# The instruction between the waits and the indirect gathers on the GpSimd queue, in the expert and combine phases

A Trainium2 kernel in raw Bass, reviewed for correctness before it was run.

## The reference

~~~python
import numpy as np
import jax
import jax.numpy as jnp
def _softmax(x, axis=-1):
    return jax.nn.softmax(x, axis=axis)
def _gelu(x):
    return jax.nn.gelu(x, approximate=True)
def _silu(x):
    return jax.nn.silu(x)
def _sigmoid(x):
    return jax.nn.sigmoid(x)
def _layernorm(x, axis=-1, eps=1e-05):
    m = jnp.mean(x, axis=axis, keepdims=True)
    v = jnp.var(x, axis=axis, keepdims=True)
    return (x - m) / jnp.sqrt(v + eps)
def _scatter_add(tgt, idx, src, axis=0):
    return tgt.at[idx].add(src)
def _segment_sum(src, seg, n):
    return jax.ops.segment_sum(src, seg, n)
kernel_name = 'mk_seq_preln_d1_jaxref_r4_1a1d56'
def setup_inputs(seed: int=0):
    np.random.seed(seed)
    _w = jnp.asarray
    def _L0_attn_setup():
        import jax, jax.numpy as jnp
        import numpy as np
        D_MODEL = 512
        D_INNER = 1024
        D_STATE = 16
        DT_RANK = 128
        D_CONV = 4
        EPS = 1e-05
        def _rmsnorm(x, w):
            return x * jax.lax.rsqrt(jnp.mean(jnp.square(x), axis=-1, keepdims=True) + EPS) * w
        def _depthwise_causal_conv(x, conv_w, conv_b):
            k = conv_w[:, None, :]
            y = jax.lax.conv_general_dilated(x, k, window_strides=(1,), padding=((D_CONV - 1, 0),), dimension_numbers=('NWC', 'WIO', 'NWC'), feature_group_count=D_INNER)
            return y + conv_b
        def _selective_scan(u, delta, A, B, C, D):
            deltaA = jnp.exp(jnp.einsum('bld,dn->bldn', delta, A))
            deltaBu = jnp.einsum('bld,bln,bld->bldn', delta, B, u)
            dA = jnp.moveaxis(deltaA, 1, 0)
            dBu = jnp.moveaxis(deltaBu, 1, 0)
            Ct = jnp.moveaxis(C, 1, 0)
            b, l, d = u.shape
            n = A.shape[1]
            def step(h, inputs):
                dA_t, dBu_t, C_t = inputs
                h = h * dA_t + dBu_t
                y = jnp.einsum('bdn,bn->bd', h, C_t)
                return (h, y)
            h0 = jnp.zeros((b, d, n), u.dtype)
            _, ys = jax.lax.scan(step, h0, (dA, dBu, Ct))
            y = jnp.moveaxis(ys, 0, 1)
            return y + u * D
        key = jax.random.key(seed)
        ks = jax.random.split(key, 10)
        b, l = (1, 256)
        s = 0.02
        x = jax.random.normal(ks[0], (b, l, D_MODEL), jnp.float32)
        w_norm = jnp.ones((D_MODEL,), jnp.float32)
        W_in = jax.random.normal(ks[1], (D_MODEL, 2 * D_INNER), jnp.float32) * s
        conv_w = jax.random.normal(ks[2], (D_CONV, D_INNER), jnp.float32) * 0.3
        conv_b = jnp.zeros((D_INNER,), jnp.float32)
        W_xp = jax.random.normal(ks[3], (D_INNER, DT_RANK + 2 * D_STATE), jnp.float32) * s
        W_dt = jax.random.normal(ks[4], (DT_RANK, D_INNER), jnp.float32) * s
        b_dt = jnp.full((D_INNER,), -4.0, jnp.float32)
        A_log = jnp.log(jnp.tile(jnp.arange(1, D_STATE + 1, dtype=jnp.float32), (D_INNER, 1)))
        D = jnp.ones((D_INNER,), jnp.float32)
        W_out = jax.random.normal(ks[5], (D_INNER, D_MODEL), jnp.float32) * s
        return dict(x=x, w_norm=w_norm, W_in=W_in, conv_w=conv_w, conv_b=conv_b, W_xp=W_xp, W_dt=W_dt, b_dt=b_dt, A_log=A_log, D=D, W_out=W_out)
    _L0_attn_in = _L0_attn_setup()
    def _L0_ffn_setup():
        import jax, jax.numpy as jnp
        import numpy as np
        from jax import lax
        H = 512
        I = 256
        E = 32
        K = 4
        SH_I = 512
        EPS = 1e-06
        def _rmsnorm(x, w, eps=EPS):
            var = jnp.mean(jnp.square(x.astype(jnp.float32)), axis=-1, keepdims=True)
            return (x * lax.rsqrt(var + eps)).astype(x.dtype) * w
        key = jax.random.key(seed)
        ks = jax.random.split(key, 8)
        s = lambda d: 1.0 / np.sqrt(d)
        return {'x': jax.random.normal(ks[0], (2, 512, H), jnp.float32), 'norm_w': jnp.ones((H,), jnp.float32), 'router_w': jax.random.normal(ks[1], (E, H), jnp.float32) * s(H), 'w1': jax.random.normal(ks[2], (E, H, 2 * I), jnp.float32) * s(H), 'w2': jax.random.normal(ks[3], (E, I, H), jnp.float32) * s(I), 'sg': jax.random.normal(ks[4], (H, SH_I), jnp.float32) * s(H), 'su': jax.random.normal(ks[5], (H, SH_I), jnp.float32) * s(H), 'sd': jax.random.normal(ks[6], (SH_I, H), jnp.float32) * s(SH_I)}
    _L0_ffn_in = _L0_ffn_setup()
    _d = {'L0_attn_x': _L0_attn_in['x'], 'L0_attn_w_norm': _L0_attn_in['w_norm'], 'L0_attn_W_in': _L0_attn_in['W_in'], 'L0_attn_conv_w': _L0_attn_in['conv_w'], 'L0_attn_conv_b': _L0_attn_in['conv_b'], 'L0_attn_W_xp': _L0_attn_in['W_xp'], 'L0_attn_W_dt': _L0_attn_in['W_dt'], 'L0_attn_b_dt': _L0_attn_in['b_dt'], 'L0_attn_A_log': _L0_attn_in['A_log'], 'L0_attn_D': _L0_attn_in['D'], 'L0_attn_W_out': _L0_attn_in['W_out'], 'L0_ffn_norm_w': _L0_ffn_in['norm_w'], 'L0_ffn_router_w': _L0_ffn_in['router_w'], 'L0_ffn_w1': _L0_ffn_in['w1'], 'L0_ffn_w2': _L0_ffn_in['w2'], 'L0_ffn_sg': _L0_ffn_in['sg'], 'L0_ffn_su': _L0_ffn_in['su'], 'L0_ffn_sd': _L0_ffn_in['sd']}
    _x0 = _d['L0_attn_x']
    _d['L0_attn_x'] = jax.random.normal(jax.random.fold_in(jax.random.key(seed), 1), (2, 1024, 512), dtype=_x0.dtype)
    del _x0
    return _d
def reference(L0_attn_x, L0_attn_w_norm, L0_attn_W_in, L0_attn_conv_w, L0_attn_conv_b, L0_attn_W_xp, L0_attn_W_dt, L0_attn_b_dt, L0_attn_A_log, L0_attn_D, L0_attn_W_out, L0_ffn_norm_w, L0_ffn_router_w, L0_ffn_w1, L0_ffn_w2, L0_ffn_sg, L0_ffn_su, L0_ffn_sd):
    def _L0_attn_ref(x, w_norm, W_in, conv_w, conv_b, W_xp, W_dt, b_dt, A_log, D, W_out):
        import jax, jax.numpy as jnp
        import numpy as np
        D_MODEL = 512
        D_INNER = 1024
        D_STATE = 16
        DT_RANK = 128
        D_CONV = 4
        EPS = 1e-05
        def _rmsnorm(x, w):
            return x * jax.lax.rsqrt(jnp.mean(jnp.square(x), axis=-1, keepdims=True) + EPS) * w
        def _depthwise_causal_conv(x, conv_w, conv_b):
            k = conv_w[:, None, :]
            y = jax.lax.conv_general_dilated(x, k, window_strides=(1,), padding=((D_CONV - 1, 0),), dimension_numbers=('NWC', 'WIO', 'NWC'), feature_group_count=D_INNER)
            return y + conv_b
        def _selective_scan(u, delta, A, B, C, D):
            deltaA = jnp.exp(jnp.einsum('bld,dn->bldn', delta, A))
            deltaBu = jnp.einsum('bld,bln,bld->bldn', delta, B, u)
            dA = jnp.moveaxis(deltaA, 1, 0)
            dBu = jnp.moveaxis(deltaBu, 1, 0)
            Ct = jnp.moveaxis(C, 1, 0)
            b, l, d = u.shape
            n = A.shape[1]
            def step(h, inputs):
                dA_t, dBu_t, C_t = inputs
                h = h * dA_t + dBu_t
                y = jnp.einsum('bdn,bn->bd', h, C_t)
                return (h, y)
            h0 = jnp.zeros((b, d, n), u.dtype)
            _, ys = jax.lax.scan(step, h0, (dA, dBu, Ct))
            y = jnp.moveaxis(ys, 0, 1)
            return y + u * D
        xn = _rmsnorm(x, w_norm)
        xz = xn @ W_in
        xs, res = jnp.split(xz, 2, axis=-1)
        xs = _depthwise_causal_conv(xs, conv_w, conv_b)
        xs = jax.nn.silu(xs)
        A = -jnp.exp(A_log)
        xdbc = xs @ W_xp
        dt_r = xdbc[..., :DT_RANK]
        B = xdbc[..., DT_RANK:DT_RANK + D_STATE]
        C = xdbc[..., DT_RANK + D_STATE:]
        delta = jax.nn.softplus(dt_r @ W_dt + b_dt)
        y = _selective_scan(xs, delta, A, B, C, D)
        y = y * jax.nn.silu(res)
        out = y @ W_out + x
        return out
    def _L0_ffn_ref(x, norm_w, router_w, w1, w2, sg, su, sd):
        import jax, jax.numpy as jnp
        import numpy as np
        from jax import lax
        H = 512
        I = 256
        E = 32
        K = 4
        SH_I = 512
        EPS = 1e-06
        def _rmsnorm(x, w, eps=EPS):
            var = jnp.mean(jnp.square(x.astype(jnp.float32)), axis=-1, keepdims=True)
            return (x * lax.rsqrt(var + eps)).astype(x.dtype) * w
        B, S, _ = x.shape
        residual = x
        h = _rmsnorm(x, norm_w)
        flat = h.reshape(-1, H)
        T = flat.shape[0]
        logits = flat.astype(jnp.float32) @ router_w.T
        scores = jax.nn.softmax(logits, axis=-1)
        topk_w, topk_ids = lax.top_k(scores, K)
        topk_w = topk_w / jnp.sum(topk_w, axis=-1, keepdims=True)
        ids = topk_ids.reshape(-1)
        sort_idx = jnp.argsort(ids)
        tok_idx = sort_idx // K
        xs = jnp.take(flat, tok_idx, axis=0)
        group_sizes = jnp.bincount(ids, length=E).astype(jnp.int32)
        gu = lax.ragged_dot(xs, w1, group_sizes)
        g, u = jnp.split(gu, 2, axis=-1)
        act = jax.nn.silu(g) * u
        ys = lax.ragged_dot(act, w2, group_sizes)
        y = jnp.zeros((T * K, H), ys.dtype).at[sort_idx].set(ys)
        routed = jnp.sum(y.reshape(T, K, H) * topk_w[..., None].astype(ys.dtype), axis=1)
        shared = jax.nn.silu(flat @ sg) * (flat @ su) @ sd
        out = residual + (routed + shared).reshape(B, S, H)
        return out
    x = L0_attn_x
    x = x + _L0_attn_ref(_layernorm(x, axis=-1), L0_attn_w_norm, L0_attn_W_in, L0_attn_conv_w, L0_attn_conv_b, L0_attn_W_xp, L0_attn_W_dt, L0_attn_b_dt, L0_attn_A_log, L0_attn_D, L0_attn_W_out)
    x = x + _L0_ffn_ref(_layernorm(x, axis=-1), L0_ffn_norm_w, L0_ffn_router_w, L0_ffn_w1, L0_ffn_w2, L0_ffn_sg, L0_ffn_su, L0_ffn_sd)
    return x
_drawn_inputs = setup_inputs
def setup_inputs(seed=0):
    import zlib
    import numpy as np
    out = dict(_drawn_inputs(seed))
    spreads = {'L0_attn_w_norm': (1.0, 0.2),
     'L0_attn_conv_b': (0.0, 0.1),
     'L0_attn_b_dt': (-4.0, 0.2),
     'L0_attn_D': (1.0, 0.2),
     'L0_ffn_norm_w': (1.0, 0.2)}
    factors = {}
    for name, (base, spread) in spreads.items():
        noise = np.random.default_rng([zlib.crc32(name.encode()), seed]).standard_normal(out[name].shape)
        drawn = base * np.exp(spread * noise) if base else spread * noise
        out[name] = jnp.asarray(drawn.astype(out[name].dtype))
    for name, factor in factors.items():
        out[name] = (out[name] * factor).astype(out[name].dtype)
    return out
~~~

## The kernel before

This version passed the check below.

Parts that the change does not touch are left out, as marked.

~~~python
from contextlib import ExitStack
import numpy as np
import concourse.bass as bass
from concourse import mybir
ALU = mybir.AluOpType
ACT = mybir.ActivationFunctionType
AX = mybir.AxisListType
F32 = mybir.dt.float32
I32 = mybir.dt.int32
U32 = mybir.dt.uint32
P = 128
NB, LEN, DM = 2, 1024, 512
T = NB * LEN
TT = T // P
DI, NS, DR, KW = 1024, 16, 128, 4
KC = DM // P
DC = DI // P
SEG = 512
HALVES = LEN // SEG
ST = SEG // P
Q = 4
NQ = NS // Q
E, FI, TOPK = 32, 256, 4
FC = FI // P
SH = 512
NT = T * TOPK // P + E
RING = 4
EPS_LN, EPS_RMS_A, EPS_RMS_F = 1e-5, 1e-5, 1e-6
# ... lines 29 to 38 left out
def constants(nc, c, ctx, dram):
    sb = lambda name, shape, dt=F32: ctx.enter_context(nc.sbuf_tensor(name, shape, dt))
    c.ident, c.ones, c.tri = sb("ident", [P, P]), sb("ones", [P, P]), sb("tri", [P, P])
    made = ctx.enter_context(nc.semaphore("const_made"))
    with nc.Block() as block:
        @block.gpsimd
        def _(eng):
            eng.memset(c.ident[:], 0.0).then_inc(made, 1)
            eng.memset(c.ones[:], 1.0).then_inc(made, 1)
            eng.wait_ge(made, 2)
            eng.affine_select(out=c.ident[:], in_=c.ident[:], compare_op=ALU.not_equal, fill=1.0, base=0,
                              pattern=[[-1, P]], channel_multiplier=1).then_inc(made, 1)
            eng.affine_select(out=c.tri[:], in_=c.ones[:], compare_op=ALU.is_gt, fill=0.0, base=0,
                              pattern=[[1, P]], channel_multiplier=-1).then_inc(made, 1)
            eng.wait_ge(made, 4)
def mamba(nc, c, dram):
    ctx = ExitStack()
    with ctx:
        def sb(name, shape, dt=F32):
            return ctx.enter_context(nc.sbuf_tensor(name, shape, dt))
        def sem(name):
            return ctx.enter_context(nc.semaphore(name))
        bank = [ctx.enter_context(nc.psum_tensor(f"bank{i}", [P, SEG], F32)) for i in range(8)]
# ... lines 62 to 95 left out
        S = {n: sem("m_" + n) for n in names}
# ... lines 97 to 102 left out
        NW = 16 * len(loads)
        DVE_LINKS, ACT_LINKS = 2 * ST + 1 + DC * (KW + 1), 2
# ... lines 105 to 114 left out
        with nc.Block() as block:
# ... lines 116 to 154 left out
            def _(eng):
# ... lines 156 to 163 left out
                def segment(b, th, s):
# ... lines 165 to 204 left out
                    def prep_b(d, u):
# ... lines 206 to 208 left out
                        eng.wait_ge(S["pe_hold"], g * 2 + 2)
                        eng.activation(spdu[:, u, :], spdu[:, u, :], ACT.Ln, bias=c.ones[:, 0:1])\
                            .then_inc(S["sp_ready"], 1)
                    def prep_c(d, u):
# ... lines 213 to 237 left out
            def _(eng):
# ... lines 239 to 245 left out
                eng.wait_ge(S["aneg_ready"], 1)
                eng.tensor_scalar(a_neg[:], a_neg[:], -1.0, None, ALU.mult).then_inc(S["aneg_ready"], 1)
                def segment(b, th, s):
                    ch = Chain(eng, S["dve_chain"], s * DVE_LINKS)
# ... lines 250 to 259 left out
                    for i in range(ST):
                        eng.tensor_scalar(xl[:, i, :], xin[:, i, :], mv[:, i, 0:1], rstd[:, i:i + 1],
                                          ALU.subtract, ALU.mult).then_inc(S["xl_ready"], 1)
                    eng.wait_ge(S["ssq_ready"], (s + 1) * ST)
                    eng.tensor_scalar(ms[:], ssq[:], 1.0 / DM, EPS_RMS_A, ALU.mult, ALU.add).then_inc(S["ms_ready"], 1)
                    eng.wait_ge(S["rrms_ready"], s + 1)
                    eng.wait_ge(S["xr_ready"], (s + 1) * ST)
                    for i in range(ST):
                        eng.scalar_tensor_tensor(xl[:, i, :], xl[:, i, :], rrms[:, i:i + 1], norm_w[:],
                                                 ALU.mult, ALU.mult).then_inc(S["xn_ready"], 1)
                    for d in range(DC):
                        x = xraw[:, d % 2, :]
# ... lines 272 to 279 left out
                        ch.add(eng.tensor_scalar(y, x[:, KW - 1:], conv_w[:, d, KW - 1:KW], conv_b[:, d:d + 1],
                                                 ALU.mult, ALU.add))
                        for k in range(KW - 2, -1, -1):
                            ch.settle()
                            ins = eng.scalar_tensor_tensor(y, x[:, k:k + SEG], conv_w[:, d, k:k + 1], y, ALU.mult, ALU.add)
                            if k:
                                ch.add(ins)
# ... lines 287 to 289 left out
                    def prep(d, u):
# ... lines 291 to 295 left out
                        eng.tensor_tensor(spdu[:, u, :], delta[:, u, :], xs[:, bass.ds(d, 1), :].rearrange("p a t -> p (a t)"),
                                          ALU.mult).then_inc(S["du_ready"], 1)
                    def gating(d, u):
                        g = s * DC + d
                        x = xs[:, bass.ds(d, 1), :].rearrange("p a t -> p (a t)")
                        eng.wait_ge(S["y_summed"], g * NQ + (NQ + 2))
                        eng.scalar_tensor_tensor(gate[:], x, d_skip[:, bass.ds(d, 1)], bank[4 + u][:],
                                                 ALU.mult, ALU.add).then_inc(S["gated"], 1)
                        eng.wait_ge(S["gated"], g + 1 + 2)
                        eng.wait_ge(S["z_evac"], g + 1 + 1)
                        eng.tensor_tensor(x, gate[:], zs[:, u, :], ALU.mult).then_inc(S["yg_ready"], 1)
                    prep(0, 0)
                    def chunk(d, u, first, last):
                        g = s * DC + d
                        for q in range(NQ):
                            G = g * NQ + q
# ... lines 312 to 316 left out
                            eng.tensor_tensor(h[:, q % 2], spdu[:, u, :].unsqueeze(1).to_broadcast([P, Q, SEG]),
                                              b_rep[:, Q * q:Q * q + Q, :], ALU.mult).then_inc(S["bquad_used"], 1)
                            eng.wait_ge(S["bquad_used"], G + (1 + DC * NQ))
                            for j in range(Q):
                                eng.wait_ge(S["da_ready"], g * NS + (q * Q + j + 1))
                                init = 0.0 if th == 0 else state[:, bass.ds(d * NS + (q * Q + j), 1)]
                                eng.tensor_tensor_scan(h[:, q % 2, j, :], bank[j][:], h[:, q % 2, j, :], init,
                                                       ALU.mult, ALU.add).then_inc(S["scan_done"], 1)
                            if not first and q == 1:
                                gating(d - 1, 1 - u)
# ... lines 327 to 337 left out
            def _(eng):
                eng.sem_inc(S["cmul_done"], DC * NQ)
                def segment(b, th, s):
# ... lines 341 to 343 left out
                    def chunk(d, u, first, last):
                        g = s * DC + d
                        for q in range(NQ):
                            G = g * NQ + q
# ... lines 348 to 350 left out
                            eng.wait_ge(S["y_summed"], G + 1)
                            ins = eng.tensor_tensor(hc[:, q % 2], h[:, q % 2], c_rep[:, Q * q:Q * q + Q, :], ALU.mult)
                            if th == 0:
                                ins = eng.tensor_copy(state[:, bass.ds(d * NS + q * Q, Q)], h[:, q % 2, :, SEG - 1])
# ... lines 355 to 358 left out
            def _(eng):
# ... lines 360 to 362 left out
                def segment(b, th, s):
# ... lines 364 to 396 left out
                    def chunk(d, u, first, last):
# ... lines 398 to 401 left out
                        for q in range(NQ):
                            G = g * NQ + q
# ... lines 404 to 424 left out
def tokens(nc, c, dram):
    ctx = ExitStack()
    with ctx:
        def sb(name, shape, dt=F32):
            return ctx.enter_context(nc.sbuf_tensor(name, shape, dt))
        bank = [ctx.enter_context(nc.psum_tensor(f"tbank{i}", [P, 512], F32)) for i in range(8)]
# ... lines 431 to 447 left out
        S = {n: ctx.enter_context(nc.semaphore("t_" + n)) for n in names}
        loads = [(norm_w[:], bcast(dram.norm_w, [P, DM])), (w_r[:], dram.router_w), (w_g[:], dram.sg),
                 (w_u[:], dram.su), (w_d[:], dram.sd)]
        NG = TT // ST
        DVE_LINKS = 2 * ST + 1
# ... lines 453 to 458 left out
        with nc.Block() as block:
# ... lines 460 to 519 left out
            def _(eng):
# ... lines 521 to 524 left out
                def norm(g):
# ... lines 526 to 536 left out
                    for i in range(ST):
                        eng.tensor_scalar(xl[:, i, :], x1[:, i, :], mv[:, i, 0:1], rstd[:, i:i + 1],
                                          ALU.subtract, ALU.mult).then_inc(S["xl_ready"], 1)
                    eng.wait_ge(S["ssq_ready"], g * ST + ST)
                    eng.tensor_scalar(ms[:], ssq[:], 1.0 / DM, EPS_RMS_F, ALU.mult, ALU.add).then_inc(S["ms_ready"], 1)
                    eng.wait_ge(S["rrms_ready"], g + 1)
                    eng.wait_ge(S["tp_done"], g * ST + 0) if not isinstance(g, int) else None
                    eng.wait_ge(c.flat_stored, g * 16) if not isinstance(g, int) else None
                    for i in range(ST):
                        eng.scalar_tensor_tensor(flat[:, i, :], xl[:, i, :], rrms[:, i:i + 1], norm_w[:],
                                                 ALU.mult, ALU.mult).then_inc(S["flat_ready"], 1)
                    assert ch.n == DVE_LINKS, ch.n
                def work(g):
                    def mult(i):
                        eng.wait_ge(S["silu_done"], g * ST + (i + 1))
                        eng.wait_ge(S["at_done"], g * ST + (i + 1))
                        eng.tensor_tensor(act[:, i % 2], gs[:, i % 2], bank[4 + 2 * (i % 2)][:], ALU.mult)\
                            .then_inc(S["act_ready"], 1)
                    def add(i):
# ... lines 556 to 558 left out
                        eng.tensor_tensor(b, b, bank[i % 2][:], ALU.add).then_inc(S["sd_added"], 1)
                    mult(0), mult(1), add(0), mult(2), add(1), mult(3), add(2)
                    eng.wait_ge(S["logits_done"], g + 1)
                    eng.tensor_scalar(c.logits[:, bass.ds(g * ST, ST), :], bank[2][:, 0:ST * E].rearrange("p (t e) -> p t e", t=ST),
# ... lines 563 to 616 left out
def routing(nc, c, dram):
    ctx = ExitStack()
    with ctx:
        def sb(name, shape, dt=F32):
            return ctx.enter_context(nc.sbuf_tensor(name, shape, dt))
        rank_ps = ctx.enter_context(nc.psum_tensor("rank_ps", [P, TT * E], F32))
        count_ps = ctx.enter_context(nc.psum_tensor("count_ps", [P, 512], F32))
        list_ps = ctx.enter_context(nc.psum_tensor("list_ps", [P, 512], F32))
# ... lines 625 to 633 left out
        NM = T // P
# ... lines 635 to 645 left out
        S = {n: ctx.enter_context(nc.semaphore("r_" + n)) for n in names}
        with nc.Block() as block:
# ... lines 648 to 657 left out
            def _(eng):
# ... lines 659 to 674 left out
                ch.settle()
                ch.add(eng.tensor_tensor(prob[:], prob[:], row(sm[:], E), ALU.mult))
                ch.settle()
                for t in range(TT):
# ... lines 679 to 686 left out
                ch.settle()
                ch.add(eng.tensor_tensor(c.weight[:], top[:, :, 0:TOPK], row(sm[:], TOPK), ALU.mult))
                ex = iota[:, 0:E].unsqueeze(1).to_broadcast([P, TT, E])
                for k in range(TOPK):
# ... lines 691 to 693 left out
                ch.add(eng.tensor_tensor(hit[:], oh[:, 2], oh[:, 3], ALU.add))
                ch.settle()
                ch.add(eng.tensor_tensor(mask[:], mask[:], hit[:], ALU.add))
                for t in range(TT):
                    ch.settle()
                    ch.add(eng.tensor_tensor(cum[:, t + 1, :], cum[:, t, :], mask[:, t, :], ALU.add))
                ch.settle()
                eng.memset(hit[:], 0.0).then_inc(S["mask_ready"], 1)
                eng.wait_ge(S["counted"], 1)
                ch.add(eng.tensor_copy(cnt[:], count_ps[:, 0:E]))
                ch.settle()
                ch.add(eng.tensor_tensor(cmp[:], row(cnt[:], NM), thr[:].unsqueeze(1).to_broadcast([P, E, NM]), ALU.is_gt))
                ch.settle()
                ch.add(eng.tensor_reduce(nt[:], cmp[:], AX.X, ALU.add))
                ch.settle()
                ch.add(eng.tensor_tensor_scan(end[:], nt[:], zero[:], 0.0, ALU.add, ALU.add))
                ch.settle()
                ch.add(eng.tensor_tensor(off[:], end[:], nt[:], ALU.subtract))
                ch.settle()
                ch.add(eng.tensor_scalar(off[:], off[:], float(P), None, ALU.mult))
                ch.settle()
                ch.add(eng.tensor_tensor(posn[:], rank_ps[:].rearrange("p (t e) -> p t e", t=TT),
                                         off[:].unsqueeze(1).to_broadcast([P, TT, E]), ALU.add))
                for k in range(TOPK):
                    ch.settle()
                    ch.add(eng.tensor_tensor(hit[:], oh[:, k], posn[:], ALU.mult))
                    ch.settle()
                    ch.add(eng.tensor_reduce(c.dest[:, 0:TT, k], hit[:], AX.X, ALU.add))
                ch.settle()
                flat_dest = c.dest[:, 0:TT, :].rearrange("p t k -> p (t k)")
                ch.add(eng.tensor_copy(dest_i[:], flat_dest))
                ch.settle()
                ch.add(eng.tensor_scalar(lo_i[:], dest_i[:], P - 1, None, ALU.bitwise_and))
                ch.add(eng.tensor_scalar(hi_i[:], dest_i[:], P.bit_length() - 1, None, ALU.arith_shift_right))
                ch.settle()
                ch.add(eng.tensor_copy(lo[:], lo_i[:]))
                ch.add(eng.tensor_copy(hi[:], hi_i[:]))
                ch.settle()
                ch.add(eng.tensor_tensor(ecmp[:], end[0:1, :].unsqueeze(1).to_broadcast([1, NT, E]),
                                         iota[0:1, 0:NT].unsqueeze(2).to_broadcast([1, NT, E]), ALU.is_le))
                ch.settle()
                ch.add(eng.tensor_reduce(etile[:], ecmp[:], AX.X, ALU.add))
                ch.settle()
                ch.add(eng.tensor_scalar(etile[:], etile[:], float(E - 1), None, ALU.min))
                ch.settle()
                ch.add(eng.tensor_scalar(c.tile_need[:], etile[:], 1.0, None, ALU.add))
                ch.add(eng.tensor_copy(c.tile_ring[:], etile[:]))
                ch.add(eng.tensor_scalar(c.expert_end[:], end[0:1, :], 1.0, None, ALU.add))
                ch.settle()
                ch.add(eng.tensor_scalar(c.tile_ring[:], c.tile_ring[:], RING - 1, None, ALU.bitwise_and))
                eng.sem_inc(S["placed"], 1)
                with eng.Fori(0, TT) as t:
                    for k in range(TOPK):
                        at = bass.ds(t * TOPK + k, 1)
                        eng.wait_ge(S["placed"], t * TOPK + (k + 1))
                        eng.tensor_scalar(oh_lo[:, k], iota[:], lo[:, at], None, ALU.is_equal).then_inc(S["hot_ready"], 1)
                        eng.tensor_scalar(oh_hi[:, k], iota[:, 0:NT], hi[:, at], tok[:, bass.ds(t, 1)], ALU.is_equal,
                                          ALU.mult).then_inc(S["hot_ready"], 1)
                eng.wait_ge(S["listed"], 1)
                ch.add(eng.tensor_copy(c.slot_token[:, 0:NT], list_ps[:, 0:NT]))
                ch.settle()
            @block.tensor
            def _(eng):
                eng.sem_inc(S["placed"], TOPK - 1)
                eng.wait_ge(S["mask_ready"], 1)
                for t in range(TT):
                    eng.matmul(rank_ps[:, t * E:(t + 1) * E], c.tri[:], mask[:, t, :], start=True, stop=False)
                    eng.matmul(rank_ps[:, t * E:(t + 1) * E], c.ones[:], cum[:, t, :], start=False, stop=True)
                eng.matmul(count_ps[:, 0:E], c.ones[:], cum[:, TT, :], start=True, stop=True).then_inc(S["counted"], 1)
                def place(t, k, **flags):
                    eng.wait_ge(S["hot_ready"], (t * TOPK + (k + 1)) * 2)
                    return eng.matmul(list_ps[:, 0:NT], oh_lo[:, k], oh_hi[:, k], skip_group_check=True, **flags)\
                        .then_inc(S["placed"], 1)
                for k in range(TOPK):
                    place(0, k, start=(k == 0), stop=False)
                with eng.Fori(1, TT) as t:
                    for k in range(TOPK):
                        place(t, k, start=False, stop=False)
                eng.wait_ge(S["placed"], TT * TOPK + TOPK)
                eng.sem_inc(S["listed"], 1)
def experts(nc, c, dram):
    ctx = ExitStack()
    with ctx:
        def sb(name, shape, dt=F32):
            return ctx.enter_context(nc.sbuf_tensor(name, shape, dt))
        U = 4
        xT_ps = [ctx.enter_context(nc.psum_tensor(f"xT_ps{i}", [P, 512], F32)) for i in range(2)]
        h_ps = [ctx.enter_context(nc.psum_tensor(f"h_ps{i}", [P, 512], F32)) for i in range(2)]
        aT_ps = [ctx.enter_context(nc.psum_tensor(f"aT_ps{i}", [P, 512], F32)) for i in range(2)]
        y_ps = [ctx.enter_context(nc.psum_tensor(f"y_ps{i}", [P, 512], F32)) for i in range(2)]
        which = sb("which", [P, U], I32)
        xg = sb("xg", [P, U, DM])
        xT = sb("xT", [P, 2, KC, P])
        gs = sb("gs", [P, 2, FI])
        act = sb("act", [P, 2, FI])
        aT = sb("aT", [P, 2, FC, P])
        y = sb("y", [P, U, DM])
        names = ("which_ready xT_done xT_ready h_done silu_done act_ready aT_done aT_ready y_done y_ready "
                 "tile_done expert_ready").split()
        S = {n: ctx.enter_context(nc.semaphore("e_" + n)) for n in names}
        gathered = [ctx.enter_context(nc.semaphore(f"e_gathered{u}")) for u in range(U)]
        stored = [ctx.enter_context(nc.semaphore(f"e_stored{u}")) for u in range(U)]
        def tiles(eng, body):
            with eng.Fori(0, NT // U) as r:
                for p in range(0, U, 2):
                    body(r, p)
        with nc.Block() as block:
            @block.sync
            def _(eng):
                for e in range(RING - 1):
                    eng.wait_ge(c.w_landed[e], 32)
                    eng.sem_inc(S["expert_ready"], 1)
                with eng.Fori(0, E // RING - 1) as r:
                    for u in range(RING):
                        last = eng.value_load(c.expert_end[0:1, bass.ds(r * RING + u, 1)], min_val=1, max_val=NT + 1)
                        eng.wait_ge(S["tile_done"], last)
                        ds = bass.ds(r * RING + (RING + u), 1)
                        eng.dma_start(c.w1r[:, u], dram.w1[ds].rearrange("a p k n -> (a p) k n")).then_inc(c.w_landed[u], 16)
                        eng.dma_start(c.w2r[:, u], dram.w2[ds].rearrange("a p k n -> (a p) k n")).then_inc(c.w_landed[u], 16)
                        prev = (u - 1) % RING
                        eng.wait_ge(c.w_landed[prev], r * 32 + (32 if u == 0 else 64))
                        eng.sem_inc(S["expert_ready"], 1)
                eng.wait_ge(c.w_landed[RING - 1], E // RING * 32)
                eng.sem_inc(S["expert_ready"], 1)
            @block.gpsimd
            def _(eng):
                ticks = eng.alloc_register("ticks")
                eng.reg_mov(ticks, 0)
                with eng.Fori(0, NT // U) as r:
                    for u in range(U):
                        eng.wait_ge(S["xT_done"], r * U + (u + 1))
                        eng.wait_ge(S["which_ready"], r * U + (u + 1))
                        eng.reg_add(ticks, ticks, 1)
                        eng.indirect_dma_start(out=xg[:, u, :], out_offset=None, in_=dram.flat,
                                               in_offset=bass.IndirectOffsetOnAxis(ap=which[:, u:u + 1], axis=0))\
                            .then_inc(gathered[u], 16)
            @block.scalar
            def _(eng):
                for u in range(U):
                    eng.sem_inc(stored[u], 16)
                eng.sem_inc(S["xT_ready"], 2)
                eng.sem_inc(S["aT_ready"], 2)
                def pair(r, p):
                    for i in (0, 1):
                        j = r * U + (p + i)
                        eng.wait_ge(S["xT_done"], j + (1 + U))
                        eng.activation(xT[:, i], xT_ps[i][:].rearrange("p (k t) -> p k t", k=KC), ACT.Copy)\
                            .then_inc(S["xT_ready"], 1)
                    for i in (0, 1):
                        j = r * U + (p + i)
                        eng.wait_ge(S["h_done"], j + 1)
                        eng.wait_ge(S["act_ready"], j + 1)
                        eng.activation(gs[:, i], h_ps[i][:, 0:FI], ACT.Silu).then_inc(S["silu_done"], 1)
                    for i in (0, 1):
                        j = r * U + (p + i)
                        eng.wait_ge(S["aT_done"], j + (1 + 2))
                        eng.activation(aT[:, i], aT_ps[i][:, 0:FI].rearrange("p (k t) -> p k t", k=FC), ACT.Copy)\
                            .then_inc(S["aT_ready"], 1)
                    for i in (0, 1):
                        j = r * U + (p + i)
                        eng.wait_ge(S["y_ready"], j + (1 + 2))
                        eng.dma_start(dram.ys[bass.ds(j, 1)].rearrange("a p n -> (a p) n"), y[:, p + i, :])\
                            .then_inc(stored[p + i], 16)
                tiles(eng, pair)
                for u in range(U):
                    eng.wait_ge(stored[u], NT // U * 16 + 16)
            @block.vector
            def _(eng):
                eng.sem_inc(S["act_ready"], 2)
                eng.sem_inc(S["y_ready"], 2)
                for u in range(U):
                    eng.tensor_copy(which[:, u:u + 1], c.slot_token[:, u:u + 1]).then_inc(S["which_ready"], 1)
                def pair(r, p):
                    for i in (0, 1):
                        j = r * U + (p + i)
                        eng.wait_ge(S["silu_done"], j + 1)
                        eng.wait_ge(S["aT_done"], j + 1)
                        eng.tensor_tensor(act[:, i], gs[:, i], h_ps[i][:, FI:2 * FI], ALU.mult).then_inc(S["act_ready"], 1)
                    for i in (0, 1):
                        eng.wait_ge(gathered[p + i], r * 16 + 16)
                        eng.tensor_scalar(which[:, p + i:p + i + 1], c.slot_token[:, bass.ds(r * U + (p + i + U), 1)], 0.0, None,
                                          ALU.add).then_inc(S["which_ready"], 1)
                    for i in (0, 1):
                        j = r * U + (p + i)
                        eng.wait_ge(S["y_done"], j + 1)
                        eng.wait_ge(stored[p + i], r * 16 + 16)
                        eng.tensor_scalar(y[:, p + i, :], y_ps[i][:], 0.0, None, ALU.add).then_inc(S["y_ready"], 1)
                tiles(eng, pair)
            @block.tensor
            def _(eng):
                eng.sem_inc(S["xT_done"], U)
                eng.sem_inc(S["aT_done"], 2)
                eng.sem_inc(S["tile_done"], 1)
                def pair(r, p):
                    for i in (0, 1):
                        j = r * U + (p + i)
                        eng.wait_ge(gathered[p + i], r * 16 + 16)
                        eng.wait_ge(S["xT_ready"], j + 1)
                        for k in range(KC):
                            ins = eng.transpose(xT_ps[i][:, k * P:(k + 1) * P], xg[:, p + i, k * P:(k + 1) * P], c.ident[:])
                        ins.then_inc(S["xT_done"], 1)
                    ring = []
                    for i in (0, 1):
                        j = r * U + (p + i)
                        ring.append(eng.value_load(c.tile_ring[0:1, bass.ds(j, 1)], min_val=0, max_val=RING - 1))
                        need = eng.value_load(c.tile_need[0:1, bass.ds(j, 1)], min_val=1, max_val=E)
                        eng.wait_ge(S["expert_ready"], need)
                        eng.wait_ge(S["xT_ready"], j + (1 + 2))
                        eng.wait_ge(S["act_ready"], j + 1)
                        for k in range(KC):
                            ins = eng.matmul(h_ps[i][:], xT[:, i, k, :], c.w1r[:, bass.ds(ring[i], 1), k, :].rearrange("p a n -> p (a n)"),
                                             start=(k == 0), stop=(k == KC - 1))
                        ins.then_inc(S["h_done"], 1)
                    for i in (0, 1):
                        j = r * U + (p + i)
                        eng.wait_ge(S["act_ready"], j + (1 + 2))
                        eng.wait_ge(S["aT_ready"], j + 1)
                        for k in range(FC):
                            ins = eng.transpose(aT_ps[i][:, k * P:(k + 1) * P], act[:, i, k * P:(k + 1) * P], c.ident[:])
                        ins.then_inc(S["aT_done"], 1)
                    for i in (0, 1):
                        j = r * U + (p + i)
                        eng.wait_ge(S["aT_ready"], j + (1 + 2))
                        eng.wait_ge(S["y_ready"], j + 1)
                        for k in range(FC):
                            ins = eng.matmul(y_ps[i][:], aT[:, i, k, :], c.w2r[:, bass.ds(ring[i], 1), k, :].rearrange("p a n -> p (a n)"),
                                             start=(k == 0), stop=(k == FC - 1))
                        ins.then_inc(S["y_done"], 1)
                        eng.wait_ge(S["y_done"], j + 1)
                        eng.sem_inc(S["tile_done"], 1)
                tiles(eng, pair)
def combine(nc, c, dram):
    ctx = ExitStack()
    with ctx:
        def sb(name, shape, dt=F32):
            return ctx.enter_context(nc.sbuf_tensor(name, shape, dt))
        U = 2
        where = sb("where", [P, U, TOPK], I32)
        rows = sb("rows", [P, U, TOPK, DM])
        names = "where_ready added summed".split()
        S = {n: ctx.enter_context(nc.semaphore("c_" + n)) for n in names}
        gathered = [ctx.enter_context(nc.semaphore(f"c_gathered{u}")) for u in range(U)]
        stored = ctx.enter_context(nc.semaphore("c_stored"))
        with nc.Block() as block:
            @block.gpsimd
            def _(eng):
                ticks = eng.alloc_register("c_ticks")
                eng.reg_mov(ticks, 0)
                with eng.Fori(0, TT // U) as r:
                    for u in range(U):
                        t = r * U + u
                        eng.wait_ge(S["summed"], t + 1)
                        eng.wait_ge(S["where_ready"], t + 1)
                        eng.reg_add(ticks, ticks, 1)
                        for k in range(TOPK):
                            eng.indirect_dma_start(out=rows[:, u, k, :], out_offset=None, in_=dram.ys_rows,
                                                   in_offset=bass.IndirectOffsetOnAxis(ap=where[:, u, k:k + 1], axis=0))\
                                .then_inc(gathered[u], 16)
            @block.vector
            def _(eng):
                eng.sem_inc(S["summed"], 2)
                for u in range(U):
                    eng.tensor_copy(where[:, u, :], c.dest[:, u, :]).then_inc(S["where_ready"], 1)
                with eng.Fori(0, TT // U) as r:
                    for u in range(U):
                        t = r * U + u
                        b = c.base[:, bass.ds(t, 1), :].rearrange("p a n -> p (a n)")
                        eng.wait_ge(gathered[u], r * (16 * TOPK) + 16 * TOPK)
                        eng.tensor_scalar(where[:, u, :], c.dest[:, bass.ds(t + U, 1), :].rearrange("p a k -> p (a k)"), 0.0,
                                          None, ALU.add).then_inc(S["where_ready"], 1)
                        for k in range(TOPK):
                            if k:
                                eng.wait_ge(S["added"], t * (TOPK - 1) + k)
                            w = c.weight[:, bass.ds(t, 1), k:k + 1].rearrange("p a k -> p (a k)")
                            eng.scalar_tensor_tensor(b, rows[:, u, k, :], w, b, ALU.mult, ALU.add)\
                                .then_inc(S["added" if k < TOPK - 1 else "summed"], 1)
            @block.sync
            def _(eng):
                with eng.Fori(0, TT) as t:
                    eng.wait_ge(S["summed"], t + (1 + 2))
                    eng.dma_start(dram.out[bass.ds(t, 1)].rearrange("a p n -> (a p) n"),
                                  c.base[:, bass.ds(t, 1), :].rearrange("p a n -> p (a n)")).then_inc(stored, 16)
                eng.wait_ge(stored, 16 * TT)
def build(nc, dram):
    class Shared:
        pass
    c = Shared()
    with ExitStack() as ctx:
        def sb(name, shape, dt=F32):
            return ctx.enter_context(nc.sbuf_tensor(name, shape, dt))
        constants(nc, c, ctx, dram)
        mamba(nc, c, dram)
        c.base = sb("base", [P, TT, DM])
        c.logits = sb("logits", [P, TT, E])
        c.weight = sb("weight", [P, TT, TOPK])
        c.dest = sb("dest", [P, TT + 2, TOPK])
        c.slot_token = sb("slot_token", [P, NT + RING])
        c.tile_ring, c.tile_need = sb("tile_ring", [1, NT], I32), sb("tile_need", [1, NT], I32)
        c.expert_end = sb("expert_end", [1, E], I32)
        c.w1r, c.w2r = sb("w1_ring", [P, RING, KC, 2 * FI]), sb("w2_ring", [P, RING, FC, DM])
        c.w_landed = [ctx.enter_context(nc.semaphore(f"w_landed{u}")) for u in range(RING)]
        c.flat_stored = ctx.enter_context(nc.semaphore("flat_stored"))
        tokens(nc, c, dram)
        routing(nc, c, dram)
        experts(nc, c, dram)
        combine(nc, c, dram)
class Dram:
    pass
def tensors(nc, arrays):
    d = Dram()
    for name, a in arrays.items():
        d.__dict__[name] = nc.dram_tensor("in_" + name, a.shape, mybir.dt.from_np(a.dtype), kind="ExternalInput").ap()
    d.bcd = nc.dram_tensor("bcd", (NB * HALVES, 2 * NS, SEG), F32, kind="Internal").ap()
    d.out = nc.dram_tensor("out", (TT, P, DM), F32, kind="ExternalOutput").ap()
    d.x1 = nc.dram_tensor("x1", (TT, P, DM), F32, kind="Internal").ap()
    d.flat = nc.dram_tensor("flat", (T, DM), F32, kind="Internal").ap()
    d.flat_seg = d.flat.rearrange("(s t p) n -> s p t n", t=ST, p=P)
    d.ys = nc.dram_tensor("ys", (NT, P, DM), F32, kind="Internal").ap()
    d.ys_rows = d.ys.rearrange("j p n -> (j p) n")
    d.x_seg = d.x.rearrange("(s t) p n -> s p t n", t=ST)
    d.x1_seg = d.x1.rearrange("(s t) p n -> s p t n", t=ST)
    return d
def kernel(**inputs):
    import concourse.bacc as bacc
    from concourse.bass_utils import run_bass_kernel_spmd as run
    g = {k: np.asarray(v) for k, v in inputs.items()}
    a = lambda n: g["L0_attn_" + n]
    cont = np.ascontiguousarray
    col = lambda v, *rest: cont(np.moveaxis(v.reshape(-1, P, *rest), 0, 1))
    w_in = a("W_in").reshape(KC, P, 2, DC, P)
    arrays = {
        "x": cont(a("x").reshape(TT, P, DM)),
        "w_norm": cont(a("w_norm").reshape(1, DM)),
        "w_in_x": cont(w_in[:, :, 0].reshape(KC, P, DI).transpose(1, 0, 2)),
        "w_in_res": cont(w_in[:, :, 1].transpose(2, 1, 0, 3)),
        "conv_w": cont(a("conv_w").reshape(KW, DC, P).transpose(2, 1, 0)),
        "conv_b": col(a("conv_b")), "b_dt": col(a("b_dt")), "d_skip": col(a("D")),
        "a_log": cont(a("A_log").reshape(DC, P, NS).transpose(1, 0, 2).reshape(P, DC * NS)),
        "w_xp": col(a("W_xp"), DR + 2 * NS),
        "w_dt": cont(a("W_dt").reshape(DR, DC, P).transpose(1, 0, 2)),
        "w_out": col(a("W_out"), DM),
        "norm_w": cont(g["L0_ffn_norm_w"].reshape(1, DM)),
        "router_w": col(g["L0_ffn_router_w"].T, E),
        "sg": col(g["L0_ffn_sg"], SH), "su": col(g["L0_ffn_su"], SH), "sd": col(g["L0_ffn_sd"], DM),
        "w1": cont(g["L0_ffn_w1"].reshape(E, KC, P, 2 * FI).transpose(0, 2, 1, 3)),
        "w2": cont(g["L0_ffn_w2"].reshape(E, FC, P, DM).transpose(0, 2, 1, 3)),
# ... lines 1040 to 1046 left out
~~~

## The change

Each GpSimd gather must start only when its destination slot is free and its row indices are ready. A register increment used to stand between the two waits and the indirect DMA. The new version puts a small GpSimd multiply there, `held = ones * ones` on a `[P, 1]` tile, so that a real engine instruction takes the waits and the gathers follow it on the same queue. Indices, destinations and semaphore protocol stay as they were.

~~~diff
--- before.py
+++ after.py
@@ -782,8 +782,9 @@
         aT_ps = [ctx.enter_context(nc.psum_tensor(f"aT_ps{i}", [P, 512], F32)) for i in range(2)]
         y_ps = [ctx.enter_context(nc.psum_tensor(f"y_ps{i}", [P, 512], F32)) for i in range(2)]
         which = sb("which", [P, U], I32)
         xg = sb("xg", [P, U, DM])
+        held = sb("held", [P, 1])
         xT = sb("xT", [P, 2, KC, P])
         gs = sb("gs", [P, 2, FI])
         act = sb("act", [P, 2, FI])
         aT = sb("aT", [P, 2, FC, P])
@@ -816,15 +817,13 @@
                 eng.wait_ge(c.w_landed[RING - 1], E // RING * 32)
                 eng.sem_inc(S["expert_ready"], 1)
             @block.gpsimd
             def _(eng):
-                ticks = eng.alloc_register("ticks")
-                eng.reg_mov(ticks, 0)
                 with eng.Fori(0, NT // U) as r:
                     for u in range(U):
                         eng.wait_ge(S["xT_done"], r * U + (u + 1))
                         eng.wait_ge(S["which_ready"], r * U + (u + 1))
-                        eng.reg_add(ticks, ticks, 1)
+                        eng.tensor_tensor(held[:], c.ones[:, 0:1], c.ones[:, 0:1], ALU.mult)
                         eng.indirect_dma_start(out=xg[:, u, :], out_offset=None, in_=dram.flat,
                                                in_offset=bass.IndirectOffsetOnAxis(ap=which[:, u:u + 1], axis=0))\
                             .then_inc(gathered[u], 16)
             @block.scalar
@@ -929,23 +928,22 @@
             return ctx.enter_context(nc.sbuf_tensor(name, shape, dt))
         U = 2
         where = sb("where", [P, U, TOPK], I32)
         rows = sb("rows", [P, U, TOPK, DM])
+        held = sb("c_held", [P, 1])
         names = "where_ready added summed".split()
         S = {n: ctx.enter_context(nc.semaphore("c_" + n)) for n in names}
         gathered = [ctx.enter_context(nc.semaphore(f"c_gathered{u}")) for u in range(U)]
         stored = ctx.enter_context(nc.semaphore("c_stored"))
         with nc.Block() as block:
             @block.gpsimd
             def _(eng):
-                ticks = eng.alloc_register("c_ticks")
-                eng.reg_mov(ticks, 0)
                 with eng.Fori(0, TT // U) as r:
                     for u in range(U):
                         t = r * U + u
                         eng.wait_ge(S["summed"], t + 1)
                         eng.wait_ge(S["where_ready"], t + 1)
-                        eng.reg_add(ticks, ticks, 1)
+                        eng.tensor_tensor(held[:], c.ones[:, 0:1], c.ones[:, 0:1], ALU.mult)
                         for k in range(TOPK):
                             eng.indirect_dma_start(out=rows[:, u, k, :], out_offset=None, in_=dram.ys_rows,
                                                    in_offset=bass.IndirectOffsetOnAxis(ap=where[:, u, k:k + 1], axis=0))\
                                 .then_inc(gathered[u], 16)
~~~

## The check

The check is the build for the chip, then a run in the instruction-level simulator with its race detector on. The run must end, and the outputs must be finite and agree with the reference within bounds. The ways it can end:

A. it passes
B. a data race: two accesses to the same memory (SBUF, PSUM or DRAM) that nothing orders, a PSUM bank conflict among them
C. a semaphore race: a wait that different increments can meet, or an increment or clear that is not ordered with a wait and can change what the wait sees
D. deadlock or hang: instructions wait on each other for ever, whether the build finds the cycle, the simulator stops, or the run times out
E. NaN or inf turns up in an output or on the way
F. wrong values: finite, but they differ from the reference by more than the check allows
G. a read of memory that was never written or still holds another tile's data, or an access out of bounds
H. the build refuses the kernel: no space, an operand or instruction that the hardware rules do not allow, or a check of the builder such as low-precision accumulation
I. the chip stops the program with an error

## The review, before the run

**Same-engine rewrites of `held` (least trusted).** The line `eng.tensor_tensor(held[:], c.ones[:, 0:1], c.ones[:, 0:1], ALU.mult)` runs 96 times in `experts` (NT = 64 + 32, 24 trips of 4) and 16 times in `combine`. It carries no `then_inc`, and every run writes the same bytes.
- In `experts`, tile j waits `xT_done >= j + 1` with a head start of 4. That proves tile j-4 was transposed and says nothing about the write at j-1. Consecutive writes are therefore ordered only by GpSimd program order.
- Nobody reads `held`, so the hazard is write after write only. The GpSimd page of the Trainium skill says each core handles its own 16 partitions and takes instructions in turn, so both writes to a partition come from one core, in order. The stale case it describes is a read of another core's partitions.
- The kernel already relies on in-order completion within an engine. On GpSimd in `mamba`, `ins` is rebound to the `state` copy when `th == 0`, so the `hc` multiply before it does not carry that increment itself.
- A detector that demands a semaphore for every same-engine overlap would still report this. No visible line rewrites a scratch tile unordered outside PSUM, so the doubt stays open.

**Do the waits still hold the gathers?** `which[:, u]` is written by VectorE and read by the indirect DMA. The order is `eng.wait_ge(S["which_ready"], r * U + (u + 1))`.
- If the builder attaches that wait to the multiply, the gather must not overtake it. Both are GpSimd work: the Trainium skill's DMA page says Q7 cores generate GpSimd descriptors, and its PSUM page calls the GpSimd queue strict FIFO.
- In `combine`, four gathers follow one multiply, all behind it on that queue.
- If the detector treated DMA issue as independent of the engine queue, the race would be on `which` or `where`. This is less likely.

**Counts.**
- `which_ready`: 4 at the start plus one per tile. Tile j needs j + 1, which for j >= 4 is the increment after gather j-4 landed.
- `xT_done`: 4 + 96 increments; GpSimd's largest wait is 96.
- `gathered[u]`: 16 per trip, waited at `r * 16 + 16`. In `combine` it is 64 per trip, waited at `r * (16 * TOPK) + 16 * TOPK`.
- `summed`: 2 + 16 increments; GpSimd waits up to 16.
- The multiply increments nothing, so no wait gains another source. The removed registers had no other visible use.

**Slots.** `xg[:, u]` is overwritten only after the transpose of tile j-4. `rows[:, u]` is overwritten only after the `summed` of token tile t-2. Both are unchanged.

**Reuse of `held` after `experts`.** `combine` may place `rows` over the freed `held`, and the last write of `held` raises no semaphore. The gather for tile 95 is queued behind that write. The block exit lies between as well. `c_held` has no later user.

**Reads.** `c.ones` is written once in `constants`, followed by `eng.wait_ge(made, 4)`, and stays allocated. Nothing writes it later in the code shown. There is no uninitialised read.

**Legality.** GpSimd already runs an fp32 `tensor_tensor` multiply in `mamba`. All operands are SBUF, `[128, 1]`, fp32, with no PSUM operand. Register-valued waits before a `tensor_tensor` already occur on VectorE and GpSimd.

**Space.** Four more bytes, before padding, sit beside about 27 KB of `experts` buffers, 48 KB of weight rings and 32 KB of `base` per partition. The fp32 tiles after `held` stay 4-byte aligned. The names `held` and `c_held` differ.

**Numerics.** `held` is 1.0 and feeds nothing. The data path is unchanged.

Chances: A 0.59, B 0.31, C 0.02, D 0.02, E 0.005, F 0.015, G 0.01, H 0.02, I 0.01.

Forecast: A.

## The result

The version failed with a data race.

~~~text
RaceCondition: Single-core race (core 0)
WRITE(held) without proper synchronization with prior op WRITE(held) which is Pool instruction #239, but this WRITE is only synchronized with Pool instructions through #238.
Prior Instruction I-5742 :  PL TensorTensor wait:S[e_which_ready]>=R[Pool_tmp_5738] out=[dt.float32@held_set:[[1, 128], [1, 1]]] in=[dt.float32@ones_set:[[128, 128], [1, 1]], dt.float32@ones_set:[[128, 128], [1, 1]]] op=AluOpType.mult 
Current Instruction I-5750 :  PL TensorTensor wait:S[e_which_ready]>=R[Pool_tmp_5746] out=[dt.float32@held_set:[[1, 128], [1, 1]]] in=[dt.float32@ones_set:[[128, 128], [1, 1]], dt.float32@ones_set:[[128, 128], [1, 1]]] op=AluOpType.mult 
~~~

## The repair

A later version passed the same check. Against the failing version:

~~~diff
--- before.py
+++ after.py
@@ -784,19 +784,19 @@
         which = sb("which", [P, U], I32)
         xg = sb("xg", [P, U, DM])
         held = sb("held", [P, 1])
         xT = sb("xT", [P, 2, KC, P])
         gs = sb("gs", [P, 2, FI])
         act = sb("act", [P, 2, FI])
         aT = sb("aT", [P, 2, FC, P])
         y = sb("y", [P, U, DM])
         names = ("which_ready xT_done xT_ready h_done silu_done act_ready aT_done aT_ready y_done y_ready "
-                 "tile_done expert_ready").split()
+                 "tile_done expert_ready held").split()
         S = {n: ctx.enter_context(nc.semaphore("e_" + n)) for n in names}
         gathered = [ctx.enter_context(nc.semaphore(f"e_gathered{u}")) for u in range(U)]
         stored = [ctx.enter_context(nc.semaphore(f"e_stored{u}")) for u in range(U)]
         def tiles(eng, body):
             with eng.Fori(0, NT // U) as r:
                 for p in range(0, U, 2):
                     body(r, p)
         with nc.Block() as block:
             @block.sync
@@ -812,23 +812,25 @@
                         eng.dma_start(c.w1r[:, u], dram.w1[ds].rearrange("a p k n -> (a p) k n")).then_inc(c.w_landed[u], 16)
                         eng.dma_start(c.w2r[:, u], dram.w2[ds].rearrange("a p k n -> (a p) k n")).then_inc(c.w_landed[u], 16)
                         prev = (u - 1) % RING
                         eng.wait_ge(c.w_landed[prev], r * 32 + (32 if u == 0 else 64))
                         eng.sem_inc(S["expert_ready"], 1)
                 eng.wait_ge(c.w_landed[RING - 1], E // RING * 32)
                 eng.sem_inc(S["expert_ready"], 1)
             @block.gpsimd
             def _(eng):
+                eng.sem_inc(S["held"], 1)
                 with eng.Fori(0, NT // U) as r:
                     for u in range(U):
                         eng.wait_ge(S["xT_done"], r * U + (u + 1))
                         eng.wait_ge(S["which_ready"], r * U + (u + 1))
-                        eng.tensor_tensor(held[:], c.ones[:, 0:1], c.ones[:, 0:1], ALU.mult)
+                        eng.wait_ge(S["held"], r * U + (u + 1))
+                        eng.tensor_tensor(held[:], c.ones[:, 0:1], c.ones[:, 0:1], ALU.mult).then_inc(S["held"], 1)
                         eng.indirect_dma_start(out=xg[:, u, :], out_offset=None, in_=dram.flat,
                                                in_offset=bass.IndirectOffsetOnAxis(ap=which[:, u:u + 1], axis=0))\
                             .then_inc(gathered[u], 16)
             @block.scalar
             def _(eng):
                 for u in range(U):
                     eng.sem_inc(stored[u], 16)
                 eng.sem_inc(S["xT_ready"], 2)
                 eng.sem_inc(S["aT_ready"], 2)
@@ -924,31 +926,33 @@
 def combine(nc, c, dram):
     ctx = ExitStack()
     with ctx:
         def sb(name, shape, dt=F32):
             return ctx.enter_context(nc.sbuf_tensor(name, shape, dt))
         U = 2
         where = sb("where", [P, U, TOPK], I32)
         rows = sb("rows", [P, U, TOPK, DM])
         held = sb("c_held", [P, 1])
-        names = "where_ready added summed".split()
+        names = "where_ready added summed held".split()
         S = {n: ctx.enter_context(nc.semaphore("c_" + n)) for n in names}
         gathered = [ctx.enter_context(nc.semaphore(f"c_gathered{u}")) for u in range(U)]
         stored = ctx.enter_context(nc.semaphore("c_stored"))
         with nc.Block() as block:
             @block.gpsimd
             def _(eng):
+                eng.sem_inc(S["held"], 1)
                 with eng.Fori(0, TT // U) as r:
                     for u in range(U):
                         t = r * U + u
                         eng.wait_ge(S["summed"], t + 1)
                         eng.wait_ge(S["where_ready"], t + 1)
-                        eng.tensor_tensor(held[:], c.ones[:, 0:1], c.ones[:, 0:1], ALU.mult)
+                        eng.wait_ge(S["held"], t + 1)
+                        eng.tensor_tensor(held[:], c.ones[:, 0:1], c.ones[:, 0:1], ALU.mult).then_inc(S["held"], 1)
                         for k in range(TOPK):
                             eng.indirect_dma_start(out=rows[:, u, k, :], out_offset=None, in_=dram.ys_rows,
                                                    in_offset=bass.IndirectOffsetOnAxis(ap=where[:, u, k:k + 1], axis=0))\
                                 .then_inc(gathered[u], 16)
             @block.vector
             def _(eng):
                 eng.sem_inc(S["summed"], 2)
                 for u in range(U):
                     eng.tensor_copy(where[:, u, :], c.dest[:, u, :]).then_inc(S["where_ready"], 1)
~~~

## Which parts matter

Each of these was run through the same check:

- only the part of the repair at lines 793 to 793 (from `"tile_done expert_ready").split()`) of the failing version: failed with a data race, as before
- only the part of the repair at lines 933 to 933 (from `names = "where_ready added summed".split()`) of the failing version: failed with a data race, as before
- the repair without its part at lines 821 to 821 (from `with eng.Fori(0, NT // U) as r:`) of the failing version: deadlocked ("DeadlockException: Deadlock detected! / simulate(): machine quiescent with 7 timeline(s) still parked — deadlock: /   core 0 I-5743: parked on SemWait { wait: SyncWait { sync_type: semaphore, id: 201, ant_name: Some("e_held"), wait_mode: sem_ge_reg, wait_value: None, wait_reg: Some("Pool_tmp_5738") }, receive_overhead_ns: 35 }")
- the repair without its part at lines 825 to 825 (from `eng.tensor_tensor(held[:], c.ones[:, 0:1], c.ones[:, 0:1], ALU.mult)`) of the failing version: failed with a data race, as before
- the repair without its part at lines 940 to 940 (from `with eng.Fori(0, TT // U) as r:`) of the failing version: deadlocked ("DeadlockException: Deadlock detected! / simulate(): machine quiescent with 6 timeline(s) still parked — deadlock: /   core 0 I-6342: parked on SemWait { wait: SyncWait { sync_type: semaphore, id: 213, ant_name: Some("c_held"), wait_mode: sem_ge_reg, wait_value: None, wait_reg: Some("Pool_tmp_6337") }, receive_overhead_ns: 35 }")
- the repair without its part at lines 945 to 945 (from `eng.tensor_tensor(held[:], c.ones[:, 0:1], c.ones[:, 0:1], ALU.mult)`) of the failing version: failed with a data race ("RaceCondition: Single-core race (core 0) / WRITE(c_held) without proper synchronization with prior op WRITE(c_held) which is Pool instruction #431, but this WRITE is only synchronized with Pool instructions through #430. / Prior Instruction I-6342 :  PL TensorTensor wait:S[c_where_ready]>=R[Pool_tmp_6338] out=[dt.float32@c_held_set:[[1, 128], [1, 1]]] in=[dt.float32@ones_set:[[128, 128], [1, 1]], dt.float32@ones_set:[[128, 128], [1, 1]]] op=AluOpType.mult ")

## Why

The fault is one line in `experts`: `eng.tensor_tensor(held[:], c.ones[:, 0:1], c.ones[:, 0:1], ALU.mult)`. It writes the whole of `held` once per tile, 96 times. It carries no `then_inc`, and no wait in the loop refers to the previous write.

Take tile j, with j = r * U + u. Its two waits are `xT_done` at j + 1 and `which_ready` at j + 1.

- `xT_done` starts with `eng.sem_inc(S["xT_done"], U)`, a head start of 4. The value j + 1 therefore proves that tile j-4 was transposed.
- `which_ready` starts with four copies by VectorE. From j = 4 on, its increment for tile j follows the landing of gather j-4.

Both waits reach back four tiles. Neither says that the write at j-1 has finished. For the first four tiles they prove nothing about any multiply: tile 1 needs `xT_done >= 2` and `which_ready >= 2`, and the head starts meet both.

So write j and write j-1 overlap in all their bytes, with only GpSimd program order between them. The detector does not count that as order. The message says this: the prior write is Pool instruction #239, and the current one is synchronized "through #238". The old `reg_add(ticks, ticks, 1)` wrote no memory, so the earlier version had no such pair.

`combine` has the same shape. `eng.sem_inc(S["summed"], 2)` makes `summed >= t + 1` prove token tile t-2, not t-1. The failing run stopped at `held` first. With `experts` repaired and the part at line 945 left out, the check reports `c_held`, #431 against #430.

The repair adds a semaphore per phase. The multiply increments it, and the next multiply waits for it. With `eng.sem_inc(S["held"], 1)` as the seed, the wait at j + 1 is met only when all j earlier multiplies have completed. In `experts` the semaphore ends at 97 and the largest wait is 96. In `combine` it ends at 17 and the largest wait is 16.

The runs of parts show what each piece does:

- Without the part at line 825 or at line 945 (the wait and the increment), the race is there.
- Without the seed at line 821 or at line 940, the run deadlocks. In code order the wait for `held` comes first and the multiply that increments it comes after, on the same queue. At r = 0, u = 0 the wait needs 1, the semaphore is 0, and GpSimd waits for its own later instruction.
- Adding only a name, at line 793 or 933, leaves the race. A name only declares the semaphore that the other lines look up. Leaving a name out of the full repair was not run.

The repair orders the writes that the check complained of. It changes no data: every write to `held` is 1.0 and nothing reads it. The gather still does not wait for the multiply's semaphore, and the check accepted that.

The message does not name the trip in which the printed pair met. The evidence does not settle whether a separate slot of `held` per tile would pass (not run). The version without the multiply did pass.

## On a chip

Wrong output on a chip from this pair of writes is unlikely: the code writes 1.0 each time and never reads `held`. The GPSIMD Engine Reference of the Trainium skill says that each Q7 core serves its own 16 partitions and starts the next instruction when its share of the last is done, so both writes to a partition come from one core in turn. No chip run is shown.

## The review in hindsight

The review found the cause and chose another letter. It wrote "Consecutive writes are therefore ordered only by GpSimd program order", gave B 0.31 and forecast A.

The step that went wrong comes later in the same list: "The kernel already relies on in-order completion within an engine." The example there is an increment on a later GpSimd instruction that also stands for the `hc` multiply before it. A wait elsewhere can then see that increment; the increment and its wait are in lines left out. With `held` no wait in the loop proves the previous write, so the example does not carry over. The review also noted that every run writes the same bytes and that nobody reads `held`, but that bears on the chip and not on a detector that compares accesses.

The code showed the rule the kernel was written to. In `constants`, GpSimd waits on its own memsets with `eng.wait_ge(made, 2)` before it rewrites `c.ident`. In `routing`, `eng.memset(hit[:], 0.0)` and each later product written to `hit` have a `ch.settle()` before them. In `combine`, VectorE waits on its own `added` between updates of `b`. The review itself noted "No visible line rewrites a scratch tile unordered outside PSUM". That was evidence for B, and it was left as an open doubt.

## What to carry to other kernels

When a change adds an engine instruction off TensorE that writes memory, even a dummy one, treat its output as a buffer: find the wait or explicit drain that proves the previous write to the same bytes has completed. Program order on one engine did not satisfy this race detector, even for equal values that nobody reads. Subtract the head start from each semaphore to see which trip a wait really proves; in `experts` both awaited increments belong to tile j-4, neither proved the write at tile j-1, and the conflict was with tile j-1. If an instruction waits on its own earlier runs, check that the first trip's wait can be met, here by a seed of 1 for a wait at j + 1, or the first trip deadlocks.
